# A change to a kernel

A Trainium2 kernel in raw Bass. Each change is traced through the code before it is run; then its result is given, and at the end why.

## The inputs

From the reference program:

~~~python
kernel_name = 'mk_perceiver_d1_seqx_r4_c85bb1'
~~~

The reference program's inputs, by name, type and shape:

~~~text
x: float32 [32, 64, 512]
ctx_2048: float32 [32, 256, 512]
mask_BxSx4224_bf0: bool [32, 64, 1056]
L0_xattn_wq: float32 [512, 512]
L0_xattn_wk: float32 [512, 512]
L0_xattn_wv: float32 [512, 512]
L0_xattn_wo: float32 [512, 512]
L0_attn_W_Q: float32 [16, 512, 128]
L0_attn_b_Q: float32 [16, 128]
L0_attn_W_K: float32 [16, 512, 128]
L0_attn_b_K: float32 [16, 128]
L0_attn_W_V: float32 [16, 512, 128]
L0_attn_b_V: float32 [16, 128]
L0_attn_W_O: float32 [16, 128, 512]
L0_attn_b_O: float32 [512]
L0_ffn_gate_up_packed: int32 [2816, 64]
L0_ffn_gate_up_scales: float16 [4, 2816]
L0_ffn_down_packed: int32 [512, 176]
L0_ffn_down_scales: float16 [11, 512]
~~~

## The kernel

This version passes the check below. Parts that the changes do not touch are left out, as marked.

~~~python
from contextlib import ExitStack
import concourse.bass as bass
from concourse import mybir
F32 = mybir.dt.float32
F16 = mybir.dt.float16
I32 = mybir.dt.int32
ALU = mybir.AluOpType
ACT = mybir.ActivationFunctionType
P = 128
B, S, D = 32, 64, 512
KV = 256
TOK = B * S
TILE = 512
NT = TOK // TILE
TT = TILE // P
KD = D // P
HEADS, DH = 16, 128
HALF = DH // 2
PAIRS = HEADS // 2
# ... lines 20 to 27 left out
XATTN_SCALE = float(D) ** -0.5
HEAD_SCALE = float(DH) ** -0.5
# ... lines 30 to 76 left out
    var, half, y, y2 = stat["var"], stat["half"], stat["y"], stat["y2"]
# ... lines 78 to 90 left out
    def done(ins, wait=True):
# ... lines 92 to 111 left out
        to, from_ = dst[:, i, :], src[:, i, :]
# ... lines 113 to 129 left out
NH = TOK // HALF_TILE
def xattn_phase(nc, psum, ident, x_rows, ctx_kv, ctx_t, wq, wk, wv, wo, identity, x1_rows, w_hi, w_lo, w_rows, xn, stat,
                head_weights, hqk_hi, hqk_lo):
    with ExitStack() as ctx:
        def sb(name, shape, dt):
            return ctx.enter_context(nc.sbuf_tensor("xa_" + name, shape, dt))
        def sem(name):
            return ctx.enter_context(nc.semaphore("xa_" + name))
        xt_hi, xt_lo = sb("xt_hi", [P, 2, KD, HALF_TILE], F16), sb("xt_lo", [P, 2, KD, HALF_TILE], F16)
        q_t, k_t = sb("q_t", [P, 2, KD, HALF_TILE], F32), sb("k_t", [P, 2, KD, HALF_TILE], F32)
        v_new = sb("v_new", [P, 2, D], F32)
        kv = sb("kv", [P, 2, 4, D], F32)
# ... lines 142 to 146 left out
        att = sb("att", [P, 2, D], F32)
        att_hi, att_lo = sb("att_hi", [P, 2, KD, P], F16), sb("att_lo", [P, 2, KD, P], F16)
        x1 = sb("x1", [P, 2, 2, D], F32)
        rows_loaded = [sem("rows0_loaded"), sem("rows1_loaded")]
        x_loaded, res_loaded = [sem("x0_loaded"), sem("x1_loaded")], [sem("res0_loaded"), sem("res1_loaded")]
        first_x1_loaded = sem("first_x1_loaded")
        kv_loaded, kv_t_loaded = [sem(f"kv{p}_loaded") for p in range(2)], [sem(f"kv_t{p}_loaded") for p in range(2)]
        w_hi_done, w_lo_done = sem("w_hi_done"), sem("w_lo_done")
        head_hi_done, head_lo_done = sem("head_hi_done"), sem("head_lo_done")
        ln_step, xn_ready, xt_hi_done = sem("ln_step"), sem("xn_ready"), sem("xt_hi_done")
        x1_ln_step, x1_ready = sem("x1_ln_step"), sem("x1_ready")
        top_found, low_top_ready = sem("top_found"), sem("low_top_ready")
        inv_ready, att_hi_done = sem("inv_ready"), sem("att_hi_done")
        identity_loaded, zeros_set = sem("identity_loaded"), sem("zeros_set")
        x1_stored = [sem("even_x1_stored"), sem("odd_x1_stored")]
        turn_x = [(("x", i), 6 + i) for i in range(2)]
        before = turn_x + [(("q", i), 2 + i) for i in range(2)] + [(("k", i), 6 + i) for i in range(2)] + \
# ... lines 164 to 178 left out
        def rows_of(tensor, first, n):
            return tensor[first:first + n, :].rearrange("(b p) d -> p b d", p=P)
# ... lines 181 to 184 left out
        def _(sp):
            def load_x(j):
                sp.dma_start(xn[:, 2 * (j % 2):2 * (j % 2) + 2, :], rows_of(x_rows, j * HALF_TILE, HALF_TILE)).then_inc(x_loaded[j % 2], 16)
            def load_weight(i, w):
                sp.dma_start(w_rows[:, i % 2, :].rearrange("p (b d) -> p b d", d=D), rows_of(w, 0, D)).then_inc(rows_loaded[i % 2], 16)
# ... lines 190 to 193 left out
            def load_residual(j):
                sp.dma_start(x1[:, j % 2, :, :], rows_of(x_rows, j * HALF_TILE, HALF_TILE)).then_inc(res_loaded[j % 2], 16)
# ... lines 196 to 215 left out
            for j in range(NH):
# ... lines 217 to 231 left out
                if j == NH - 2:
# ... lines 233 to 236 left out
                    sp.dma_start(xn[:, :, :], rows_of(x1_rows, 0, TILE)).then_inc(first_x1_loaded, 16)
# ... lines 238 to 245 left out
                for p in range(2):
                    banks.wait_moved(sp, j, ("out", p))
                    sp.dma_start(x1_rows[(2 * j + p) * P:(2 * j + p + 1) * P, :], x1[:, j % 2, p, :]).then_inc(x1_stored[j % 2], 16)
# ... lines 249 to 255 left out
        def _(pe):
# ... lines 257 to 281 left out
            def project_v(j, p):
# ... lines 283 to 286 left out
                banks.fills(three_passes(pe, psum_of(t, unit), xt(j, block_of(p)), weight(2, slice(0, D))), t, unit)
# ... lines 288 to 333 left out
            def project_out(j, p):
                unit = ("out", p)
                banks.wait_room(pe, j, unit)
                banks.fills(three_passes(pe, psum_of(j, unit), cols(att_hi[:, p, :, :], att_lo[:, p, :, :], slice(0, P)),
                                         weight(3, slice(0, D))), j, unit)
# ... lines 339 to 384 left out
        def _(act):
# ... lines 386 to 389 left out
            def weight_hi(w):
                act.wait_ge(rows_loaded[w % 2], 16 * (w // 2 + 1))
                for k in range(KD):
                    act.activation(w_hi[:, w * KD + k, :], w_rows[:, w % 2, k * D:(k + 1) * D], ACT.Copy, scale=WS).then_inc(w_hi_done, 1)
# ... lines 394 to 452 left out
        def _(dve):
# ... lines 454 to 463 left out
            def weight_lo(w):
                for k in range(KD):
                    dve.wait_ge(w_hi_done, w * KD + k + 1)
                    dve.scalar_tensor_tensor(w_lo[:, w * KD + k, :], w_rows[:, w % 2, k * D:(k + 1) * D], WS, w_hi[:, w * KD + k, :],
# ... lines 468 to 495 left out
            for j in range(NH):
# ... lines 497 to 510 left out
                elif last_tile:
                    dve.wait_ge(first_x1_loaded, 16)
                    layernorm(dve, 0, xn, xn, stat, x1_ln_step, x1_ready)
# ... lines 514 to 540 left out
                self.where[unit] = (bank, self.uses[s][bank])
                self.uses[s][bank] += 1
    def bank(self, unit):
        return self.where[unit][0]
    def earlier(self, runs, unit):
        bank, count = self.where[unit]
        for s, n in runs.items():
            if self.uses[s][bank]:
                count = n * self.uses[s][bank] + count
        return count
    def wait_room(self, pe, runs, unit):
        n = self.earlier(runs, unit)
        if not (isinstance(n, int) and n == 0):
            pe.wait_ge(self.moved[self.bank(unit)], n)
    def wait_filled(self, eng, runs, unit):
        eng.wait_ge(self.filled[self.bank(unit)], self.earlier(runs, unit) + 1)
    def wait_moved(self, eng, runs, unit):
        eng.wait_ge(self.moved[self.bank(unit)], self.earlier(runs, unit) + 1)
    def fills(self, ins, unit):
        ins.then_inc(self.filled[self.bank(unit)], 1)
    def moves(self, ins, unit):
        ins.then_inc(self.moved[self.bank(unit)], 1)
HEADS_SMALL = 6
WO_STEP = 4
MERGE_BANKS = (4, 0)
class Early:
    def __init__(self, hqk_hi, hqk_lo):
        flat = hqk_lo[:, :, :].rearrange("p a n -> p (a n)")
        at = [0]
        def take(n):
            at[0] += n
            return flat[:, at[0] - n:at[0]]
        half = HEADS // 2
        self.x2 = hqk_hi[:, :, :].rearrange("p a n -> p (a n)").bitcast(F32).rearrange("p (b d) -> p b d", d=D)
        self.second_z = tuple(take(half * TILE).rearrange("p (h t) -> p h t", t=TILE) for _ in range(2))
        self.b_o = take(2 * D).bitcast(F32)
        self.codes = take(2 * GU).bitcast(I32)
        self.gu_scale_f16 = take(KD * 2 * FB)
        self.shift = take(2).bitcast(I32)
class EarlySems:
    def __init__(self, nc, ctx):
        self.z_loaded = ctx.enter_context(nc.semaphore("early_z_loaded"))
        self.x1_loaded = ctx.enter_context(nc.semaphore("early_x1_loaded"))
        self.b_loaded = ctx.enter_context(nc.semaphore("early_b_loaded"))
        self.small_loaded = ctx.enter_context(nc.semaphore("early_small_loaded"))
        self.codes_loaded = ctx.enter_context(nc.semaphore("early_codes_loaded"))
def codes_of(gu_codes, g):
    words = gu_codes[WORDS * g:WORDS * (g + 1), :]
    return words.unsqueeze(0).broadcast_to([8, WORDS, GU])
def merge_heads(pe, out, z, wo_hi, wo_lo, half, at):
    z_hi, z_lo = z
    n = HEADS // 2
    for i in range(n):
        head = half * n + i
        pe.matmul(out, z_hi[:, i, at], wo_hi[:, head, :], start=(head == 0), stop=False)
        pe.matmul(out, z_hi[:, i, at], wo_lo[:, head, :], start=False, stop=False)
# ... lines 597 to 604 stand in the diff
    with ExitStack() as ctx:
        def sb(name, shape, dt):
            return ctx.enter_context(nc.sbuf_tensor("hd_" + name, shape, dt))
        def sem(name):
            return ctx.enter_context(nc.semaphore("hd_" + name))
        WIDE = HEADS * DH
        SEQS = TILE // S
        wv_hi, wv_lo = sb("wv_hi", [P, KD, WIDE], F16), sb("wv_lo", [P, KD, WIDE], F16)
        xt_hi, xt_lo = sb("xt_hi", [P, KD, TILE], F16), sb("xt_lo", [P, KD, TILE], F16)
        bias = sb("bias", [P, 2, 2, PAIRS], F32)
        bias_v = sb("bias_v", [P, HEADS], F32)
        cos, sin = sb("cos", [P, S], F32), sb("sin", [P, S], F32)
        mask = sb("mask", [P, S], F32)
        products = sb("products", [P, 2, 4, TILE], F32)
        rotated = sb("rotated", [P, 2, 2, TILE], F32)
        v = sb("v", [P, TT, 2 * DH], F32)
        probs = sb("probs", [P, SEQS, S], F32)
        probs_t = sb("probs_t", [P, 2, TT, P], F32)
        top, low_top = sb("top", [P, SEQS], F32), sb("low_top", [P, SEQS], F32)
        total, inv_total = sb("total", [P, SEQS], F32), sb("inv_total", [P, SEQS], F32)
        z_hi, z_lo = sb("z_hi", [P, 2, TILE], F16), sb("z_lo", [P, 2, TILE], F16)
        loaded = [sem("rows0_loaded"), sem("rows1_loaded")]
        w_hi_done, w_lo_done = sem("w_hi_done"), sem("w_lo_done")
        x_loaded, bias_scaled = sem("x_loaded"), sem("bias_scaled")
        wo_hi_done = sem("wo_hi_done")
        ln_step, xn_ready, xt_hi_done = sem("ln_step"), sem("xn_ready"), sem("xt_hi_done")
        rotated_done, pool_rotated = sem("rotated_done"), sem("pool_rotated")
        low_top_ready, exp_done, inv_done, probs_ready = sem("low_top_ready"), sem("exp_done"), sem("inv_done"), sem("probs_ready")
        zeros_set = sem("zeros_set")
        z_hi_done, first_z_loaded = sem("z_hi_done"), sem("first_z_loaded")
        banks = Sections(nc, ctx, "hd", {
            "turn": [(("x", k), k) for k in range(KD)],
            "proj": [(("q", 0), 0), (("q", 1), 1), (("k", 0), 2), (("k", 1), 3), (("v", 0), 6), (("v", 1), 7)],
            "att": [("scores", 4), ("probs", 5), (("z", 0), 0), (("z", 1), 1)],
            "last": [("last_scores", 2), ("last_probs", 3), (("last_z", 0), 0), (("last_z", 1), 1)] +
                    [(("merge", i), MERGE_BANKS[0] + i) for i in range(TT)],
        })
        def psum_of(unit):
            return psum[:, banks.bank(unit), :]
        def rows_of(first):
            return x1_rows[first:first + TILE, :].rearrange("(b p) d -> p b d", p=P)
        class Step:
# ... lines 647 to 653 stand in the diff
                self.runs_scores = {"att": a}
                self.runs_turn = {"turn": turns, "proj": a + 1, "att": a}
                self.turns_now = turns + 1 if turn_next else turns
                g = a + 1
                self.runs_proj = {"turn": self.turns_now, "proj": g, "att": a if att else 0}
                self.runs_z = {"turn": self.turns_now, "proj": g + 1 if proj else g, "att": a}
                self.scores, self.probs, self.z = "scores", "probs", "z"
                if not proj:
                    self.runs_scores = self.runs_z
                    self.scores, self.probs, self.z = "last_scores", "last_probs", "last_z"
        def for_each_step(step):
            step(Step(0, -1, att=False))
            def tile(t, last_tile):
                for pair in range(PAIRS):
                    ends = pair == PAIRS - 1
                    step(Step(t, pair, turn_next=ends and not last_tile, proj=not (ends and last_tile), last_tile=last_tile))
            for t in range(NT):
                tile(t, t == NT - 1)
        block = ctx.enter_context(nc.Block())
        @block.sync
        def _(sp):
            for dst, src in ((cos, rope_cos), (sin, rope_sin), (mask, causal)):
                sp.dma_start(dst[:, :], src).then_inc(small_loaded_z_stored, 16)
            for w, b in enumerate((b_q, b_k)):
                sp.dma_start(bias[:, w, :, :], b).then_inc(small_loaded_z_stored, 16)
            sp.dma_start(bias_v[:, :], b_v).then_inc(small_loaded_z_stored, 16)
            for k in range(2, KD):
                sp.wait_ge(w_lo_done, k - 1)
                sp.dma_start(w_rows[:, k % 2, :], head_weights[(2 * KD + k) * P:(2 * KD + k + 1) * P, :]).then_inc(loaded[k % 2], 16)
            def load_first_z():
                sp.wait_ge(w_lo_done, KD + NT)
                sp.wait_ge(small_loaded_z_stored, 16 * (HEADS_SMALL + 2 * ((NT - 1) * PAIRS + WO_STEP + 1)))
                for half in range(2):
                    sp.dma_start(first_z[half], z_of(z_scratch, half, 0, 0)).then_inc(first_z_loaded, 16)
            def load_for_merge(last_proj):
# ... lines 689 to 699 stand in the diff
            def step(s):
                if not s.att:
                    load_wo(0)
                    return
                if not s.proj:
                    load_for_merge({"turn": NT, "proj": s.a})
                if s.pair == 0 and not s.last_tile:
                    sp.wait_ge(xt_hi_done, s.t * KD + KD)
                    sp.dma_start(xn[:, :, :], rows_of(s.t * TILE + TILE)).then_inc(x_loaded, 16)
# ... lines 709 to 716 stand in the diff
                    else:
                        load_wo(s.t + 1)
            for_each_step(step)
        @block.gpsimd
        def _(pool):
            def step(s):
                if not s.proj:
                    return
                for w in range(2):
                    banks.wait_moved(pool, s.runs_proj, ("qk"[w], 1))
                    pool.tensor_tensor(rotated[0:HALF, w, 0, :], products[0:HALF, w, 0, :], products[0:HALF, w, 2, :], ALU.subtract)
                    pool.tensor_tensor(rotated[HALF:P, w, 1, :], products[HALF:P, w, 1, :], products[HALF:P, w, 3, :],
                                       ALU.add).then_inc(pool_rotated, 1)
            for_each_step(step)
        @block.tensor
        def _(pe):
            def turn_xn(runs, nth):
                if nth is not None:
                    pe.wait_ge(xn_ready, nth * TT)
                for k in range(KD):
                    banks.wait_room(pe, runs, ("x", k))
                    for i in range(TT):
                        last = pe.transpose(psum_of(("x", k))[:, i * P:(i + 1) * P], xn[:, i, k * P:(k + 1) * P], ident[:, :])
                    banks.fills(last, ("x", k))
            turn_xn({}, None)
            for k in range(KD):
                banks.wait_moved(pe, {}, ("x", k))
            xt = [(xt_hi[:, k, :], xt_lo[:, k, :]) for k in range(KD)]
            def project(s, w, half, turned=False):
                unit = ("qk"[w], half)
                banks.wait_room(pe, s.runs_proj, unit)
                pair = s.next_pair
                cols = slice(pair * DH + half * (WIDE // 2), pair * DH + half * (WIDE // 2) + DH)
                left = [(hqk_hi[:, w * KD + k, cols], hqk_lo[:, w * KD + k, cols]) for k in range(KD)]
                for k in range(KD):
                    if turned:
                        banks.wait_moved(pe, s.runs_turn, ("x", k))
                    last = three_passes(pe, psum_of(unit), left[k:k + 1], xt[k:k + 1], first=(k == 0), final=(k == KD - 1))
                banks.fills(last, unit)
            def merge_first(s, i):
                banks.wait_room(pe, s.runs_z, ("merge", i))
                merge_heads(pe, psum_of(("merge", i)), first_z, wo_hi, wo_lo, 0, slice(i * P, (i + 1) * P))
            def step(s):
                if s.turn_next:
                    turn_xn(s.runs_turn, s.turns)
                if s.att:
                    pe.wait_ge(rotated_done, s.a * 2 + 2)
                    pe.wait_ge(pool_rotated, s.a * 2 + 2)
                    if not s.proj:
                        banks.wait_room(pe, s.runs_scores, s.scores)
                    for n in range(SEQS):
                        cols = slice(n * S, (n + 1) * S)
                        for h in range(2):
                            last = pe.matmul(psum_of(s.scores)[h * S:(h + 1) * S, cols], rotated[:, 0, h, cols],
                                             rotated[:, 1, h, cols], start=True, stop=True, skip_group_check=True)
                    banks.fills(last, s.scores)
# ... lines 773 to 791 left out
                if s.att:
# ... lines 793 to 795 left out
                    for h in range(2):
                        unit = (s.z, h)
                        banks.wait_room(pe, s.runs_z, unit)
                        for i in range(TT):
                            last = pe.matmul(psum_of(unit)[:, i * P:(i + 1) * P], v[:, i, h * DH:(h + 1) * DH], probs_t[:, h, i, :],
# ... lines 801 to 807 left out
                if s.proj:
                    for half in range(2):
                        unit = ("v", half)
                        banks.wait_room(pe, s.runs_proj, unit)
                        pair_cols = slice(s.next_pair * (2 * DH), (s.next_pair + 1) * (2 * DH))
                        right = [(wv_hi[:, k, pair_cols], wv_lo[:, k, pair_cols]) for k in range(KD)]
                        for i in range(2):
                            cols = slice((2 * half + i) * P, (2 * half + i + 1) * P)
                            last = three_passes(pe, psum_of(unit)[:, i * 2 * DH:(i + 1) * 2 * DH],
# ... lines 817 to 820 left out
        def _(act):
# ... lines 822 to 830 left out
            def step(s):
                if s.turn_next:
                    first_halves(s.runs_turn)
                if s.att:
# ... lines 835 to 845 left out
                    for h in range(2):
                        banks.wait_filled(act, s.runs_z, (s.z, h))
                        if h == 0:
                            act.wait_ge(small_loaded_z_stored, s.a * 32 + 16 * HEADS_SMALL)
                        act.activation(z_hi[:, h, :], psum_of((s.z, h)), ACT.Identity,
                                       bias=bias_v[:, s.pair * 2 + h:s.pair * 2 + h + 1]).then_inc(z_hi_done, 1)
# ... lines 852 to 857 left out
                if s.pair == WO_STEP - 1:
# ... lines 859 to 865 left out
        def _(dve):
# ... lines 867 to 875 left out
            dve.wait_ge(small_loaded_z_stored, 16 * HEADS_SMALL)
# ... lines 877 to 883 left out
            def table(t):
                return t[:, :].unsqueeze(1).broadcast_to([P, TILE // S, S])
# ... lines 886 to 898 left out
            def while_exponentials_run(s):
                if s.pair in (1, 2, 3) and not s.last_tile:
                    if s.pair == 1:
                        dve.wait_ge(x_loaded, s.t * 16 + 16)
                    layernorm(dve, s.t, xn, xn, stat, ln_step, xn_ready, parts=(s.pair,))
                if s.pair == WO_STEP:
# ... lines 905 to 908 left out
            def step(s):
                if s.turn_next:
                    second_halves(s.runs_turn, s.turns)
                if s.att:
                    banks.wait_filled(dve, s.runs_scores, s.scores)
                    for n in range(SEQS):
                        last = dve.tensor_tensor_reduce(probs[:, n, :], psum_of(s.scores)[:, n * S:(n + 1) * S], mask[:, :], 1.0, LOWEST,
                                                        ALU.add, ALU.max, top[:, n:n + 1])
                    banks.moves(last, s.scores)
                    banks.wait_moved(dve, s.runs_scores, s.scores)
                    dve.tensor_scalar(low_top[:, :], top[:, :], -HEAD_SCALE, None, ALU.mult).then_inc(low_top_ready, 1)
                    while_exponentials_run(s)
                    dve.wait_ge(exp_done, s.a + 1)
                    dve.reciprocal(inv_total[:, :], total[:, :]).then_inc(inv_done, 1)
                    dve.wait_ge(inv_done, s.a + 1)
                    dve.tensor_tensor(probs[:, :, :], probs[:, :, :], inv_total[:, :].unsqueeze(2).broadcast_to([P, SEQS, S]),
                                      ALU.mult).then_inc(probs_ready, 1)
                if s.proj:
                    rotate(s, 0)
                    rotate(s, 1)
                if s.att:
                    for h in range(2):
                        dve.wait_ge(z_hi_done, s.a * 2 + (h + 1))
                        banks.moves(dve.scalar_tensor_tensor(z_lo[:, h, :], psum_of((s.z, h)), bias_v[:, s.pair * 2 + h:s.pair * 2 + h + 1],
                                                             z_hi[:, h, :], ALU.add, ALU.subtract), (s.z, h))
            for_each_step(step)
ZW_UNSCALE = 1.0 / (AS * WS)
FS = 2.0 ** 6
HS = 1.0 / FS
FP4_AS_F16 = 2.0 ** 14
GU = 2 * FF
WORDS_DOWN = FF // 8
WORDS = 16
WHOLE = P
REST = (WORDS_DOWN - WHOLE) // 16
def decode_fp4(dve, last, codes, sign, magnitude, shift):
    dve.tensor_scalar(sign, codes, 12 - shift, 0x8000, ALU.logical_shift_left, ALU.bitwise_and)
    if shift <= 9:
        last(dve.tensor_scalar(magnitude, codes, 9 - shift, 0x0E00, ALU.logical_shift_left, ALU.bitwise_and))
    else:
        last(dve.tensor_scalar(magnitude, codes, shift - 9, 0x0E00, ALU.logical_shift_right, ALU.bitwise_and))
    last(dve.tensor_tensor(sign, sign, magnitude, ALU.bitwise_or))
def merge_phase(nc, psum, z_scratch, x1_rows, wo_hi, wo_lo, gu_codes, down_codes, down_scales,
                first_z, z_stored, early, early_sems, xn, stat, gu, gu_scale, down_hi, down_lo):
    with ExitStack() as ctx:
        def sb(name, shape, dt):
            return ctx.enter_context(nc.sbuf_tensor("mg_" + name, shape, dt))
        def sem(name):
            return ctx.enter_context(nc.semaphore("mg_" + name))
        z_pairs, x2 = (first_z, early.second_z), early.x2
        codes = early.codes, down_hi[:, :, :].rearrange("p b d -> p (b d)").bitcast(I32)
        shift, gu_scale_f16 = early.shift, early.gu_scale_f16
        down_c = sb("down_c", [P, 1 + REST, D], I32)
        down_scale = sb("down_scale", [P, 1 + REST, D], F16)
        PIECE, HALF_DOWN = 352, D // 2
        sign, magnitude = sb("sign", [P, PIECE], I32), sb("magnitude", [P, PIECE], I32)
        value = sb("value", [P, 2, PIECE], F32)
# ... lines 966 to 972 stand in the diff
        def bank_of(t, i):
            return MERGE_BANKS[t % 2] + i
        block = ctx.enter_context(nc.Block())
        gu_jobs = [(g, slice(c, c + PIECE)) for g in range(KD) for c in range(0, GU, PIECE)]
        jobs = []
        for j in range(8 + REST):
            row, bit = (0, 4 * j) if j < 8 else (j - 7, 0)
            for c in range(0, D, HALF_DOWN):
                at = slice(c, c + HALF_DOWN)
                jobs.append((down_c[:, row, at], bit, down_scale[:, row, at], down_hi[:, j, at], down_lo[:, j, at]))
        SMALL, DOWN_LOADS = 2, 1 + 8 + 2 * REST
        @block.sync
        def _(sp):
# ... lines 986 to 1021 stand in the diff
                pool.tensor_tensor(lo, value[:, n % 2, 0:hi.shape[-1]], hi, ALU.subtract).then_inc(lo_done, 1)
        @block.tensor
        def _(pe):
            for t in range(NT):
                for half in range(2):
                    if t == 0 and half == 0:
                        continue
                    if t == 0:
                        pe.wait_ge(early_sems.z_loaded, 32)
                    else:
                        pe.wait_ge(z_loaded[half], 32 * t)
                    for i in range(TT):
                        if half == 0 and t >= 2:
                            pe.wait_ge(added, (t - 2) * TT + (i + 1))
                        last = merge_heads(pe, psum[:, bank_of(t, i), :], z_pairs[half], wo_hi, wo_lo, half, slice(i * P, (i + 1) * P))
                        if half == 1 and i < TT - 1:
                            last.then_inc(merged, 1)
                    last.then_inc(z_used[half], 1)
        @block.scalar
        def _(act):
            for g in range(2, KD):
                act.wait_ge(gu_decoded, g - 1)
                act.dma_start(codes[g % 2], codes_of(gu_codes, g)).then_inc(gu_loaded[g % 2], 16)
            for n, (_, _, _, hi, _) in enumerate(jobs):
                act.wait_ge(value_ready, n + 1)
                act.activation(hi, value[:, n % 2, 0:hi.shape[-1]], ACT.Copy).then_inc(hi_done, 1)
        @block.vector
        def _(dve):
            steps = [0]
            def last(ins):
                steps[0] += 1
                ins.then_inc(step, 1)
                dve.wait_ge(step, steps[0])
            def decode_gu(job):
                g, at = gu_jobs[job]
                if job == 0:
                    dve.wait_ge(early_sems.small_loaded, 16 * SMALL)
                    dve.tensor_scalar(gu_scale[:, :], gu_scale_f16, 1.0, None, ALU.mult)
                if at.start == 0:
                    if g == 0:
                        dve.wait_ge(early_sems.codes_loaded, 16)
                    else:
                        dve.wait_ge(gu_loaded[g % 2], 16 * ((g + 1) // 2))
                    last(dve.tensor_scalar(codes[g % 2], codes[g % 2], shift[:, 0:1], None, ALU.logical_shift_right))
                decode_fp4(dve, last, codes[g % 2][:, at], sign[:, :], magnitude[:, :], 0)
                as_f16 = sign[:, :].bitcast(F16).rearrange("p (n two) -> p n two", two=2)[:, :, 0]
                decoded = dve.tensor_scalar(gu[:, g, at], as_f16, FP4_AS_F16, None, ALU.mult)
                if at.stop == GU:
                    decoded.then_inc(gu_decoded, 1)
                    dve.wait_ge(gu_decoded, g + 1)
                else:
                    last(decoded)
            def decode(job):
                if job == 0:
                    dve.wait_ge(down_loaded, 16 * DOWN_LOADS)
                    for q in range(REST):
                        last(dve.tensor_scalar(down_c[:, 1 + q, :], down_c[:, 1 + q, :], shift[:, 0:1], None, ALU.logical_shift_right))
# ... lines 1079 to 1088 left out
                as_f16 = sign[:, 0:w].bitcast(F16).rearrange("p (n two) -> p n two", two=2)[:, :, 0]
                dve.scalar_tensor_tensor(value[:, job % 2, 0:w], as_f16, FP4_AS_F16 * FS, scale, ALU.mult, ALU.mult).then_inc(value_ready, 1)
            def add(t, i):
                if i < TT - 1:
                    dve.wait_ge(merged, t * (TT - 1) + i + 1)
                else:
                    dve.wait_ge(z_used[1], t + 1)
                b = t * TT + i
                dve.wait_ge(x1_ready, b + 1)
                dve.scalar_tensor_tensor(x2[:, b, :], psum[:, bank_of(t, i), :], ZW_UNSCALE, x2[:, b, :], ALU.mult, ALU.add).then_inc(added, 1)
            pieces = len(gu_jobs) + len(jobs)
            share = -(-pieces // (NT * TT))
            for b in range(NT * TT):
# ... lines 1102 to 1107 left out
                if b == TT - 1:
                    dve.wait_ge(added, TT)
                    layernorm(dve, 0, x2[:, 0:TT, :], xn, stat, ln_step, xn_ready, by_code=True)
def ffn_phase(nc, psum, ident, x2, xn, stat, gu, gu_scale, down_hi, down_lo, h_hi, h_lo, result, out_rows):
    with ExitStack() as ctx:
        def sb(name, shape, dt):
            return ctx.enter_context(nc.sbuf_tensor("ff_" + name, shape, dt))
        def sem(name):
            return ctx.enter_context(nc.semaphore("ff_" + name))
        UNITS, SLOTS = 2 * FB, 5
        xt_hi, xt_lo = sb("xt_hi", [P, KD, TILE], F16), sb("xt_lo", [P, KD, TILE], F16)
        part = sb("part", [P, SLOTS, 2, TILE], F32)
        gate = sb("gate", [P, 2, TILE], F32)
        hidden = sb("hidden", [P, 2, TILE], F32)
        squares = sb("squares", [P, TT], F32)
        rms = {k: sb("rms_" + k, [P, TT], I32 if k == "half" else F32) for k in ("var", "half", "y", "y2")}
        ln_step, xn_ready, xt_hi_done, out_stored = sem("ln_step"), sem("xn_ready"), sem("xt_hi_done"), sem("out_stored")
        h_hi_done, h_lo_done = sem("h_hi_done"), sem("h_lo_done")
        squares_done, rms_step = sem("squares_done"), sem("rms_step")
        summed, silu_done, hidden_done = sem("summed"), sem("silu_done"), sem("hidden_done")
# ... lines 1128 to 1140 left out
        def _(sp):
            with nc.sync.Fori(0, NT) as t:
                for first, n in ((0, TT - 1), (TT - 1, 1)):
                    banks.wait_moved(sp, t, ("y", first + n - 1))
                    sp.nop(nofuse=True)
                    sp.dma_start(out_rows[bass.ds(t * TILE + first * P, n * P), :].rearrange("(b p) d -> p b d", p=P),
                                 result[:, first:first + n, :]).then_inc(out_stored, 16)
            sp.wait_ge(out_stored, 32 * NT)
        @block.gpsimd
        def _(pool):
            with nc.gpsimd.Fori(0, NT) as t:
# ... lines 1152 to 1162 left out
        def _(pe):
# ... lines 1164 to 1203 left out
            with nc.tensor.Fori(0, NT - 1) as t:
                tile(t, False)
            tile(NT - 1, True)
        @block.scalar
        def _(act):
# ... lines 1209 to 1251 left out
            with nc.scalar.Fori(0, NT - 1) as t:
                tile(t, False)
            tile(NT - 1, True)
        @block.vector
        def _(dve):
            def second_halves(t, nth):
                for k in range(KD):
                    dve.wait_ge(xt_hi_done, nth * KD + (k + 1))
                    banks.moves(dve.tensor_tensor(xt_lo[:, k, :], psum_of(t, ("x", k)), xt_hi[:, k, :], ALU.subtract), t, ("x", k))
            second_halves(None, 0)
            def tile(t, first_tile, last_tile):
                def scale_and_add(u):
                    for g in (2, 3):
                        banks.wait_filled(dve, t, (u, g))
                        banks.wait_moved(dve, t, (u, g - 2))
                        dve.nop(nofuse=True)
                        to = part[:, u % SLOTS, g - 2, :]
                        banks.moves(dve.scalar_tensor_tensor(to, psum_of(t, (u, g)), scale_of(u, g), to, ALU.mult, ALU.add), t, (u, g))
                def gated(b):
                    dve.wait_ge(summed, t * UNITS + (2 * b + 2))
                    dve.nop(nofuse=True)
                    if b >= 2:
                        dve.wait_ge(h_lo_done, t * FB + (b - 1))
                        dve.nop(nofuse=True)
                    dve.wait_ge(silu_done, t * FB + (b + 1))
                    dve.scalar_tensor_tensor(hidden[:, b % 2, :], part[:, (2 * b + 1) % SLOTS, 0, :], HS / XS, gate[:, b % 2, :],
                                             ALU.mult, ALU.mult).then_inc(hidden_done, 1)
                for b in range(FB + 1):
                    if b < FB:
                        scale_and_add(2 * b)
                        scale_and_add(2 * b + 1)
                    if b:
                        gated(b - 1)
                if not last_tile:
                    layernorm(dve, t, x2[:, bass.ds(t * TT + TT, TT), :], xn, stat, ln_step, xn_ready, by_code=True)
                    second_halves(t, t + 1)
                for part_, blocks in enumerate((range(TT - 1), range(TT - 1, TT))):
                    at = slice(blocks.start, blocks.stop)
                    dve.wait_ge(squares_done, t * TT + blocks.stop)
                    dve.nop(nofuse=True)
                    n = [part_ * RMS_STEPS]
                    def done(ins):
                        ins.then_inc(rms_step, 1)
                        n[0] += 1
                        dve.wait_ge(rms_step, t * (2 * RMS_STEPS) + n[0])
                    done(dve.tensor_scalar(rms["var"][:, at], squares[:, at], 1.0 / D, RMS_EPS, ALU.mult, ALU.add))
                    inverse_root(dve, {k: v[:, at] for k, v in rms.items()}, done)
                    if part_ == 0 and not first_tile:
                        dve.wait_ge(out_stored, t * 32)
                        dve.nop(nofuse=True)
                    for i in blocks:
                        banks.moves(dve.scalar_tensor_tensor(result[:, i, :], psum_of(t, ("y", i)), rms["y"][:, i:i + 1],
                                                             x2[:, bass.ds(t * TT + i, 1), :].rearrange("p a d -> p (a d)"),
                                                             ALU.mult, ALU.add), t, ("y", i))
            tile(0, True, False)
            with nc.vector.Fori(1, NT - 1) as t:
                tile(t, False, False)
            tile(NT - 1, False, True)
# ... lines 1310 to 1316 stand in the diff
        z_stored = ctx.enter_context(nc.semaphore("z_stored"))
        def sb(name, shape, dt):
            return ctx.enter_context(nc.sbuf_tensor(name, shape, dt))
        wo_hi, wo_lo = sb("wo_hi", [P, HEADS, D], F16), sb("wo_lo", [P, HEADS, D], F16)
        xn, stat = sb("xn", [P, TT, D], F32), stat_buffers(sb)
        w_rows = sb("w_rows", [P, 2, HEADS * DH], F32)
        first_z = tuple(w_rows[:, i, :].bitcast(F16).rearrange("p (h t) -> p h t", t=TILE) for i in range(2))
        hqk_hi, hqk_lo = sb("hqk_hi", [P, 2 * KD, HEADS * DH], F16), sb("hqk_lo", [P, 2 * KD, HEADS * DH], F16)
        early, early_sems = Early(hqk_hi, hqk_lo), EarlySems(nc, ctx)
        xattn_phase(nc, psum, ident, x.rearrange("b s d -> (b s) d"), ctx_2048, ctx_t, wq, wk, wv, wo,
                    identity, x1, wo_hi, wo_lo, w_rows, xn, stat, head_weights, hqk_hi, hqk_lo)
        heads_phase(nc, psum, ident, x1, xn, stat, head_weights, hqk_hi, hqk_lo, w_rows, b_q, b_k, b_v,
                    rope_cos, rope_sin, causal, w_o, wo_hi, wo_lo, z, first_z, z_stored,
                    early, early_sems, b_o, shifts, gu_scales, gu_codes)
        gu, gu_scale = sb("gu", [P, KD, GU], F16), sb("gu_scale", [P, 2 * FB * KD], F32)
        down_hi, down_lo = sb("down_hi", [P, FB, D], F16), sb("down_lo", [P, FB, D], F16)
        merge_phase(nc, psum, z, x1, wo_hi, wo_lo, gu_codes, down_codes, down_scales,
                    first_z, z_stored, early, early_sems, xn, stat, gu, gu_scale, down_hi, down_lo)
        flat = hqk_lo[:, :, :].rearrange("p a n -> p (a n)")
        h_hi, h_lo = (flat[:, i * FB * TILE:(i + 1) * FB * TILE].rearrange("p (b t) -> p b t", t=TILE) for i in range(2))
        result = w_rows[:, 0, :].rearrange("p (b d) -> p b d", d=D)
        ffn_phase(nc, psum, ident, early.x2, xn, stat, gu, gu_scale, down_hi, down_lo, h_hi, h_lo, result, out.rearrange("b s d -> (b s) d"))
_INS = ["x", "ctx_2048", "ctx_t", "L0_xattn_wq", "L0_xattn_wk", "L0_xattn_wv", "L0_xattn_wo",
        "head_weights", "L0_attn_b_Q", "L0_attn_b_K", "L0_attn_b_V", "L0_attn_W_O", "L0_attn_b_O",
        "L0_ffn_gate_up_packed", "L0_ffn_gate_up_scales", "L0_ffn_down_packed", "L0_ffn_down_scales"]
def _constants():
    import numpy as np
    at = np.arange(P)
    causal = np.where(at[None, :S] <= at[:, None] % S, 0.0, -1.0e30).astype(np.float32)
    inv_freq = (1.0 / np.float32(10000.0) ** (np.arange(0, DH, 2, dtype=np.float32) / np.float32(DH))).astype(np.float32)
    freqs = np.outer(inv_freq, np.arange(S, dtype=np.float32)).astype(np.float32)
    unscale = np.float32(1.0 / (XS * WS))
    rope = {f"rope_{f.__name__}": np.tile(f(freqs).astype(np.float32) * unscale, (2, 1)) for f in (np.cos, np.sin)}
    shifts = (4 * (at // 16)).astype(np.int32)[:, None]
    return {"identity": np.eye(P, dtype=np.float32), "causal": causal, **rope, "shifts": shifts}
def _hidden_order():
    import numpy as np
    at = np.arange(P)
    whole = [8 * at + j for j in range(8)]
    rest = [8 * (WHOLE + 16 * q + at % 16) + at // 16 for q in range(REST)]
    return np.concatenate(whole + rest)
def _laid_out(name, inputs):
    import numpy as np
    if name == "head_weights":
        return np.concatenate([_laid_out("L0_attn_W_" + kind, inputs) for kind in "QKV"])
    if name == "ctx_t":
        return np.asarray(inputs["ctx_2048"]).reshape(B // 2, 2, KV, KD, P).transpose(0, 4, 1, 3, 2)
    a = np.asarray(inputs[name])
    if name == "ctx_2048":
        return a.reshape(B // 2, 4, P, D).transpose(0, 2, 1, 3)
    if name.startswith("L0_xattn_w"):
        return a.T
    if name in ("L0_attn_W_Q", "L0_attn_W_K"):
        return a.reshape(HEADS, D, HALF, 2).transpose(1, 3, 0, 2).reshape(D, HEADS * DH)
    if name == "L0_attn_W_V":
        return a.transpose(1, 0, 2).reshape(D, HEADS * DH)
# ... lines 1373 to 1376 left out
    if name == "L0_attn_W_O":
        return a.transpose(1, 0, 2).reshape(DH, HEADS * D)
# ... lines 1379 to 1388 left out
def kernel(**inputs):
# ... lines 1390 to 1395 left out
    for name, a in [(n, _laid_out(n, inputs)) for n in _INS] + list(_constants().items()):
        a = _np.ascontiguousarray(a)
        arrays[f"in_{name}_dram"] = a
        args.append(nc.dram_tensor(f"in_{name}_dram", a.shape, _mybir.dt.from_np(a.dtype), kind="ExternalInput").ap())
    out = nc.dram_tensor("out_0_dram", (B, S, D), F32, kind="ExternalOutput").ap()
# ... lines 1401 to 1403 left out
~~~

## The check

Each version is built for the chip and then run in the instruction-level simulator with its race detector on. The run must end, and the outputs must be finite and agree with the reference within bounds. A version can fail by a data race, a semaphore race, a deadlock, NaN or inf, wrong values, a read of memory that it has not written, or a refusal by the build. The simulator fills memory that was never written with NaN and refuses most reads of bytes that still belong to an earlier tile.

## Change 1, to the kernel above

~~~diff
--- before.py
+++ after.py
@@ -597,8 +597,7 @@
         last = pe.matmul(out, z_lo[:, i, at], wo_hi[:, head, :], start=False, stop=(head == HEADS - 1))
     return last
 def z_of(z_scratch, hi_or_lo, half, t):
-    n = HEADS // 2
-    return z_scratch[hi_or_lo, half * n:(half + 1) * n, :, bass.ds(t * TILE, TILE)].rearrange("h d t -> d h t")
+    return z_scratch[hi_or_lo, t, half, :, :, :]
 def heads_phase(nc, psum, ident, x1_rows, xn, stat, head_weights, hqk_hi, hqk_lo, w_rows, b_q, b_k, b_v,
                 rope_cos, rope_sin, causal, w_o, wo_hi, wo_lo, z_scratch, first_z, small_loaded_z_stored,
                 early, early_sems, b_o, shifts, gu_scales, gu_codes):
@@ -647,7 +646,6 @@
             def __init__(self, t, pair, turn_next=False, att=True, proj=True, last_tile=False):
                 a, turns = t * PAIRS + pair, t + 1
                 self.a, self.t, self.pair, self.next_pair = a, t, pair, (pair + 1) % PAIRS
-                self.first_token = t * TILE
                 self.turn_next, self.att, self.proj = turn_next, att, proj
                 self.last_tile = last_tile
                 self.turns = turns
@@ -689,11 +687,12 @@
                 banks.wait_filled(sp, last_proj, ("k", 1))
                 for half in range(2):
                     sp.dma_start(early.second_z[half], z_of(z_scratch, half, 1, 0)).then_inc(early_sems.z_loaded, 16)
-                sp.dma_start(early.x2[:, 0:TT, :], rows_of(0)).then_inc(early_sems.x1_loaded, 16)
                 sp.dma_start(early.b_o, b_o.broadcast_to([P, D])).then_inc(early_sems.b_loaded, 16)
                 sp.dma_start(early.shift, shifts).then_inc(early_sems.small_loaded, 16)
                 sp.dma_start(early.gu_scale_f16, gu_scales).then_inc(early_sems.small_loaded, 16)
                 sp.dma_start(early.codes, codes_of(gu_codes, 0)).then_inc(early_sems.codes_loaded, 16)
+                for t in range(2):
+                    sp.dma_start(early.x2[:, t * TT:(t + 1) * TT, :], rows_of(t * TILE)).then_inc(early_sems.x1_loaded, 16)
             def load_wo(t):
                 sp.wait_ge(w_lo_done, t + KD)
                 sp.dma_start(w_rows[:, 0, :], w_o[:, t * (4 * D):(t + 1) * (4 * D)]).then_inc(loaded[0], 16)
@@ -709,8 +708,8 @@
                 for h in range(2):
                     banks.wait_moved(sp, s.runs_z, (s.z, h))
                 for half, z in enumerate((z_hi, z_lo)):
-                    sp.dma_start(z_scratch[half, s.pair * 2:s.pair * 2 + 2, :, s.first_token:s.first_token + TILE].rearrange("h d t -> d h t"),
-                                 z[:, :, :]).then_inc(small_loaded_z_stored, 16)
+                    n = 2 * s.pair % (HEADS // 2)
+                    sp.dma_start(z_scratch[half, s.t, 2 * s.pair // (HEADS // 2), :, n:n + 2, :], z[:, :, :]).then_inc(small_loaded_z_stored, 16)
                 if s.pair == WO_STEP:
                     if s.last_tile:
                         load_first_z()
@@ -966,7 +965,7 @@
         gu_loaded = [sem("gu0_loaded"), sem("gu1_loaded")]
         down_loaded, step, gu_decoded = sem("down_loaded"), sem("step"), sem("gu_decoded")
         hi_done, lo_done, value_ready = sem("hi_done"), sem("lo_done"), sem("value_ready")
-        x1_loaded, x1_ready = sem("x1_loaded"), sem("x1_ready")
+        x1_loaded, x1_ready = {t: sem(f"x1_{t}_loaded") for t in range(2, NT)}, sem("x1_ready")
         z_loaded = [sem("z0_loaded"), sem("z1_loaded")]
         z_used = [sem("z0_used"), sem("z1_used")]
         merged, added, ln_step, xn_ready = sem("merged"), sem("added"), sem("ln_step"), sem("xn_ready")
@@ -986,36 +985,39 @@
             def load_z(t, half):
                 for hi_or_lo, z in enumerate(z_pairs[half]):
                     sp.dma_start(z, z_of(z_scratch, hi_or_lo, half, t)).then_inc(z_loaded[half], 16)
+            def load_down():
+                sp.dma_start(down_c[:, 0, :], down_codes[0:WHOLE, :]).then_inc(down_loaded, 16)
+                for g in range(8):
+                    sp.dma_start(down_scale[16 * g:16 * g + 16, 0, :], down_scales[g:g + 1, :].broadcast_to([16, D])).then_inc(down_loaded, 16)
+                for q in range(REST):
+                    words = down_codes[WHOLE + 16 * q:WHOLE + 16 * q + 16, :]
+                    sp.dma_start(down_c[:, 1 + q, :], words.unsqueeze(0).broadcast_to([8, 16, D])).then_inc(down_loaded, 16)
+                    sp.dma_start(down_scale[:, 1 + q, :], down_scales[8 + q:9 + q, :].broadcast_to([P, D])).then_inc(down_loaded, 16)
             def load_x1(t):
                 sp.dma_start(x2[:, t * TT:(t + 1) * TT, :],
-                             x1_rows[t * TILE:(t + 1) * TILE, :].rearrange("(b p) d -> p b d", p=P)).then_inc(x1_loaded, 16)
+                             x1_rows[t * TILE:(t + 1) * TILE, :].rearrange("(b p) d -> p b d", p=P)).then_inc(x1_loaded[t], 16)
             load_z(1, 0)
             sp.dma_start(codes[1], codes_of(gu_codes, 1)).then_inc(gu_loaded[1], 16)
-            load_x1(1)
-            sp.wait_ge(z_used[1], 1)
-            load_z(1, 1)
-            for t in range(2, NT):
-                load_x1(t)
-            sp.dma_start(down_c[:, 0, :], down_codes[0:WHOLE, :]).then_inc(down_loaded, 16)
-            for g in range(8):
-                sp.dma_start(down_scale[16 * g:16 * g + 16, 0, :], down_scales[g:g + 1, :].broadcast_to([16, D])).then_inc(down_loaded, 16)
-            for q in range(REST):
-                words = down_codes[WHOLE + 16 * q:WHOLE + 16 * q + 16, :]
-                sp.dma_start(down_c[:, 1 + q, :], words.unsqueeze(0).broadcast_to([8, 16, D])).then_inc(down_loaded, 16)
-                sp.dma_start(down_scale[:, 1 + q, :], down_scales[8 + q:9 + q, :].broadcast_to([P, D])).then_inc(down_loaded, 16)
-            for t in range(2, NT):
-                if t == NT - 1:
+            for t in range(1, NT - 1):
+                sp.wait_ge(z_used[1], t)
+                load_z(t, 1)
+                load_x1(t + 1)
+                if t == NT - 2:
                     sp.wait_ge(z_stored, 16 * (HEADS_SMALL + 2 * NT * PAIRS))
-                for half in range(2):
-                    sp.wait_ge(z_used[half], t - 1 + half)
-                    load_z(t, half)
+                sp.wait_ge(z_used[0], t)
+                load_z(t + 1, 0)
+                if t == 1:
+                    load_down()
+            sp.wait_ge(z_used[1], NT - 1)
+            load_z(NT - 1, 1)
         @block.gpsimd
         def _(pool):
             pool.wait_ge(early_sems.b_loaded, 16)
-            pool.wait_ge(early_sems.x1_loaded, 16)
             for b in range(NT * TT):
-                if b == TT:
-                    pool.wait_ge(x1_loaded, 16 * (NT - 1))
+                if b == 0:
+                    pool.wait_ge(early_sems.x1_loaded, 32)
+                if b % TT == 0 and b >= 2 * TT:
+                    pool.wait_ge(x1_loaded[b // TT], 16)
                 pool.tensor_tensor(x2[:, b, :], x2[:, b, :], early.b_o, ALU.add).then_inc(x1_ready, 1)
             for n, (_, _, _, hi, lo) in enumerate(jobs):
                 pool.wait_ge(hi_done, n + 1)
@@ -1310,7 +1312,7 @@
 def whole_kernel(nc, x, ctx_2048, ctx_t, wq, wk, wv, wo, head_weights, b_q, b_k, b_v, w_o, b_o, gu_codes, gu_scales, down_codes,
                  down_scales, identity, causal, rope_cos, rope_sin, shifts, out):
     x1 = nc.dram_tensor("x1_scratch", (TOK, D), F32).ap()
-    z = nc.dram_tensor("z_scratch", (2, HEADS, DH, TOK), F16).ap()
+    z = nc.dram_tensor("z_scratch", (2, NT, 2, DH, HEADS // 2, TILE), F16).ap()
     with ExitStack() as ctx:
         psum = ctx.enter_context(nc.psum_tensor("psum", [P, 8, 512], F32))
         ident = ctx.enter_context(nc.sbuf_tensor("ident", [P, P], F32))
~~~

### Trace

1. The diff, hunk by hunk.
 - `z_of` now returns `z_scratch[hi_or_lo, t, half, :, :, :]`.
 - `self.first_token` is removed from `Step`.
 - `load_for_merge` loads two x1 tiles into `early.x2`, after the codes load; `early_sems.x1_loaded` receives two increments.
 - The z stores index the new layout with `n = 2 * s.pair % (HEADS // 2)`.
 - In the merge phase `x1_loaded` becomes a dict of semaphores for t = 2, 3.
 - The merge sync queue is reordered: `load_down`, one loop over t = 1, 2, and a tail load. The pool waits change to match.
 - The DRAM tensor `z` becomes `(2, NT, 2, DH, HEADS // 2, TILE)`.

2. Constants: TOK = 2048, NT = 4, TT = 4, KD = 4, PAIRS = 8. `REST = (FF/8 - 128)/16` agrees with FB = 8 + REST and FF = 128·FB. `codes[1]` places GU int32 in `down_hi` (FB·512 F16 = FB·256 int32 = GU), which is consistent for any FB.

3. Does the new z layout return the heads that were written? A store at pair 3 goes to index 6 // 8 = 0, n = 6, heads 6 and 7 of half 0. Pair 4 goes to 8 // 8 = 1, n = 0. Pair 7 goes to half 1, n = 6. `2 * s.pair % 8` parses as (2·pair) % 8. The destination is [128, 2, 512], the same as `z[:, :, :]`. A load yields [128, 8, 512], the shape of `first_z` (2048 F32 = 4096 F16 = 8·512) and of `second_z`. `merge_heads` reads `z_hi[:, i, at]` with head = 8·half + i. The mapping holds, and every remaining `z_of` call passes a Python t.

4. Is `first_token` read elsewhere? Its only printed reader was the replaced store. Some lines of the steps are left out, and no verdict can be rested on them.

5. Does the extra x1 tile overwrite weights still in use? `early.x2` views `hqk_hi`, 8·2048 F16 = 16 blocks of 512 F32. Tile 0 is blocks 0 to 3 (weight rows 0, 1); tile 1 is blocks 4 to 7 (rows 2, 3), the Q weights for k = 2, 3. Before the loads stands `banks.wait_filled(sp, last_proj, ("k", 1))` with `{"turn": NT, "proj": s.a}`. At s.a = 31 that asks for the 32nd K projection, the last one, since the first step and a = 0 to 30 each project. The same wait already protects `second_z`, which covers `hqk_lo` rows 0 to 3, read by the same `three_passes` calls. The Trainium skill's TensorE page says MATMULs start and complete in program order, so the fill count covers earlier Q reads. Closed.

6. Is the x1 source written by then? `rows_of(t * TILE)` for t = 1 was already loaded into `xn` at step t = 0, pair 0 of this same phase. The source of both loads comes from the previous phase and nothing in this phase writes it.

7. Is the early count complete? Two loads of 16 give 32, and pool waits `early_sems.x1_loaded, 32` at b = 0. The Trainium skill's DMA page warns that, with two DMAs in flight on one semaphore, a partial count does not prove that the first has landed; 32 is the full total. Blocks 0 to 7 are then safe.

8. Later x1 tiles: `if b % TT == 0 and b >= 2 * TT` fires at b = 8 and 12, with keys b // TT = 2 and 3. The dict has exactly 2 and 3. The sync loop calls `load_x1(t + 1)` for t = 1, 2, so keys 2 and 3. Each semaphore has a single 16. Only one semaphore is added overall in the merge phase.

9. Are z buffers reused too early? The PE increments: z_used[1] = 1 after tile 0; tile 1 gives z_used[0] = 1, z_used[1] = 2; tile 2 gives 2 and 3; tile 3 gives 3 and 4. The sync queue runs: load(1,0); wait z_used[1] ≥ 1, load(1,1); wait z_used[0] ≥ 1, load(2,0); wait z_used[1] ≥ 2, load(2,1); wait z_used[0] ≥ 2, load(3,0); wait z_used[1] ≥ 3, load(3,1). Each load follows the last reader of that buffer. The PE waits for `32 * t` per half, and each load adds 32, so the third load reaches 96 = 32·3. The second load into one half starts only after the PE passed its earlier wait, so no count is filled by a later load.

10. Are the z stores in DRAM finished? `load_first_z` waits for 16·(6 + 2·29), all stores through a = 28, issued just before. Tile 0 half 1 (a = 4 to 7), tile 1, tile 2 and tile 3 half 0 (a = 24 to 27) lie below that. Tile 3 half 1 needs a = 28 to 31; `if t == NT - 2` waits for 16·(6 + 64) at t = 2, before load(3,0) and hence before load(3,1). The full total is used.

11. Can the new order deadlock? Pool's b = 12 needs x1_loaded[3], which needs z_used[1] ≥ 2 and z_used[0] ≥ 1. Those need only PE tiles 0 and 1, which wait on z loads and not on `added`. PE tile 2 waits added ≥ 1 to 4, tile 3 added ≥ 5 to 8; those adds need x1_ready up to 8, from the early loads. Vector decode of the down weights needs `down_loaded`, issued after z_used[0] ≥ 1, again independent of the vector engine. Pool reaches the `hi_done` jobs only after b = 15, but that needs only x1_loaded[3]. Pool's x1 waits therefore cannot hold up for ever a vector wait on `lo_done` in the left-out decode lines.

12. `load_down`: the count is 1 + 8 + 2·REST, equal to DOWN_LOADS, all on one semaphore, one wait for the total. `down_c` and `down_scale` have no earlier writer in the phase. Moving it only delays the data.

13. Operand legality: the stores and loads are three-dimensional F16 copies without a cast, partition dimension DH = 128, innermost dimension 512 contiguous elements. x1 loads keep the former form at shape [128, 4, 512]. All stay far under the 65,535 descriptors per engine of the Trainium skill's DMA page.

14. Weighing: no fault was found in indices, counts, reuse or waiting cycles. The riskiest new access is the early load of x1 tile 1 over `hqk_hi` rows 2 and 3, closed by `banks.wait_filled(sp, last_proj, ("k", 1))`. Residual doubt lies in left-out lines that might name `first_token`. The forecast is that the version passes.

Verdict before the run: it passes the check (chance of passing: 92 in 100).

### Result

The version passed the check. It also gave the right result on a Trainium2 chip.

## Why change 1 passed

A near version failed with a semaphore race:

~~~text
SemaphoreRace: SP (I-10276) increments semaphore 193:mg_x1_loaded from 16 to 32 and is not ordered after Pool (I-10297)'s wait for it >= 16, which can be met by SP (I-10254) (incremented it to 16) and also by this update: on hardware the wait may pass after either.
~~~

From that version to this one:

~~~diff
--- before.py
+++ after.py
@@ -966,5 +966,5 @@
         down_loaded, step, gu_decoded = sem("down_loaded"), sem("step"), sem("gu_decoded")
         hi_done, lo_done, value_ready = sem("hi_done"), sem("lo_done"), sem("value_ready")
-        x1_loaded, x1_ready = sem("x1_loaded"), sem("x1_ready")
+        x1_loaded, x1_ready = {t: sem(f"x1_{t}_loaded") for t in range(2, NT)}, sem("x1_ready")
         z_loaded = [sem("z0_loaded"), sem("z1_loaded")]
         z_used = [sem("z0_used"), sem("z1_used")]
@@ -996,5 +996,5 @@
             def load_x1(t):
                 sp.dma_start(x2[:, t * TT:(t + 1) * TT, :],
-                             x1_rows[t * TILE:(t + 1) * TILE, :].rearrange("(b p) d -> p b d", p=P)).then_inc(x1_loaded, 16)
+                             x1_rows[t * TILE:(t + 1) * TILE, :].rearrange("(b p) d -> p b d", p=P)).then_inc(x1_loaded[t], 16)
             load_z(1, 0)
             sp.dma_start(codes[1], codes_of(gu_codes, 1)).then_inc(gu_loaded[1], 16)
@@ -1018,5 +1018,5 @@
                     pool.wait_ge(early_sems.x1_loaded, 32)
                 if b % TT == 0 and b >= 2 * TT:
-                    pool.wait_ge(x1_loaded, 16 * (b // TT - 1))
+                    pool.wait_ge(x1_loaded[b // TT], 16)
                 pool.tensor_tensor(x2[:, b, :], x2[:, b, :], early.b_o, ALU.add).then_inc(x1_ready, 1)
             for n, (_, _, _, hi, lo) in enumerate(jobs):
~~~

The place that could most easily break is the counting of x1 tiles 2 and 3. In the loop `for t in range(1, NT - 1)` the sync queue calls `load_x1(t + 1)` twice, and Pool waits between tiles, at b = 8 and b = 12.

In the near version both loads added 16 to one `x1_loaded`, and Pool waited for `16 * (b // TT - 1)`, which is 16 and then 32. Nothing orders the second load after Pool's first wait or after the first load's increments: the sync queue waits only on `z_used` and `z_stored`. The message says exactly this. The increment from 16 to 32 (I-10276) is not ordered after Pool's wait for 16 (I-10297), which either update can meet.

The rule comes from the message, and the Trainium skill's DMA page gives its ground: a DMA's sixteen increments arrive separately, so two in flight on one semaphore can fill a count before the first has landed.

Now `x1_loaded` maps 2 and 3 to separate semaphores. Each load increments `x1_loaded[t]` once by 16, and `pool.wait_ge(x1_loaded[b // TT], 16)` asks for the full total of that load alone. The two early tiles share `early_sems.x1_loaded`, but the single wait for 32 is their full total.

The trace in hindsight. Step 8 decided it: keys 2 and 3, a single 16 each; step 7 supplied the reason that, with two DMAs in flight on one semaphore, a partial count does not prove that the first has landed. Step 14 ranks the early load over `hqk_hi` as riskiest, while the near run failed on x1 counting.

Step 9 holds: each later `load_z` into one half waits on a `z_used` count that the PE raises only after its earlier wait, so no later load fills that count, and the two DMAs of one `load_z`, which share a semaphore, are awaited only at their total, 32·t.

Steps 4 and 11 touched left-out lines (`first_token`, the `lo_done` wait); the clean build and run settle both.

To carry over. When DMA loads are moved so that a consumer waits between them, check that each intermediate wait covers a semaphore whose later increments are ordered after that wait or after the increments it counts, or that each load has its own semaphore awaited at its full count.
